# A change to a kernel

A Trainium2 kernel in raw Bass. Each change is traced through the code before it is run; then its result is given, and at the end why.

## The inputs

The reference program's inputs, by name, type and shape:

~~~text
L0_attn_X: float32 [2, 4096, 256]
L0_attn_W_in: float32 [1288, 256]
L0_attn_conv_w: float32 [768, 4]
L0_attn_conv_b: float32 [768]
L0_attn_dt_bias: float32 [8]
L0_attn_A_log: float32 [8]
L0_attn_D: float32 [8]
L0_attn_norm_w: float32 [512]
L0_attn_W_out: float32 [256, 512]
L0_ffn_gate_w: float32 [256, 64]
L0_ffn_shared_gate_w: float32 [256, 1]
L0_ffn_shared_gate_up_w: float32 [256, 1024]
L0_ffn_shared_down_w: float32 [512, 256]
L0_ffn_expert_gate_up_w: float32 [64, 256, 256]
L0_ffn_expert_down_w: float32 [64, 128, 256]
~~~

## The kernel

This version passes the check below. Parts that the changes do not touch are left out, as marked.

~~~python
import numpy as np
import concourse.bass as bass
from concourse import mybir
# ... lines 4 to 9 stand in the diff
AX = mybir.AxisListType
P = 128
NB, LEN, DM = 2, 4096, 256
STEPS = LEN // P
TILES = NB * STEPS
TOK = NB * LEN
KD = DM // P
# ... lines 17 to 23 left out
NE, TOPK, CAP = 64, 8, 128
FI, FS = 128, 512
ROW = DM + NE
NEVER = -3.0e38
class Steps:
    def __init__(self, i, inner=False):
        def at(d):
            return i + d if inner or 0 <= i + d < STEPS else None
        self.cur, self.prev, self.prev2 = at(0), at(-1), at(-2)
# ... lines 33 to 38 stand in the diff
    first, last = 2, STEPS - 5
    for i in range(-2, first):
        iteration(Steps(i))
    with eng.Fori(first, last) as i:
        iteration(Steps(i, inner=True))
    for i in range(last, STEPS + 2):
        iteration(Steps(i))
def build(nc, x_d, w_in_d, conv_w_d, conv_b_d, dt_bias_d, a_log_d, d_d, norm_w_d, w_out_d,
          gate_d, sgate_d, sgu_d, sdown_d, egu_d, edown_d, out_d):
    tokens_d = nc.dram_tensor("token_table", (TOK + CAP, ROW), F32, kind="Internal").ap()
    routed_d = nc.dram_tensor("routed_sum", (TOK + CAP, DM), F32, kind="Internal").ap()
# ... lines 50 to 53 left out
    with ctx:
        def sb(name, shape, dt=F32):
            return ctx.enter_context(nc.sbuf_tensor(name, shape, dt))
        phase = []
        def sem(name):
            if not phase:
                phase.append(ExitStack())
            phase.append(phase[0].enter_context(nc.semaphore(name)))
            return phase[-1]
# ... lines 63 to 75 left out
        def sems(name, n=2):
            return [sem(f"{name}{k}") for k in range(n)]
        x_all = sb("x_all", [P, NB, STEPS, DM])
        counts = sb("counts", [P, STEPS * P])
        shared_tanh = sb("shared_tanh", [P, NB, STEPS])
        identity = sb("identity", [P, P])
        upto = sb("upto", [P, P])
# ... lines 83 to 103 stand in the diff
                                **{k: s for k, s in zip(names[1:], shape[1:])})
            return v
        w_in = view(KD, 2 * DI + 2 * NS + NH)
        w_out = view(KI, DM)
        w_gate = view(KD, NE + 1)
        w_sgate = view(KD)
# ... lines 110 to 145 left out
        logit = view(NB, NE + 1)
        top8 = view(NB, TOPK)
        neg_max = view(NB)
        expd = view(NB, NE)
        rest = view(NB, NE)
# ... lines 151 to 158 stand in the diff
        s_wload = sem("s_wload")
        s_wraw = sem("s_wraw")
        s_zero = sem("s_zero")
        s_fill = sem("s_fill")
        s_alog = sem("s_alog")
        s_prep = sem("s_prep")
        with nc.Block() as block:
# ... lines 166 to 176 left out
            @block.vector
            def _(dve):
# ... lines 179 to 185 stand in the diff
                nc.vector.tensor_copy(w_gate[:, :, NE], w_sgate)
                for k in range(KI):
                    nc.vector.tensor_scalar(w_out[:, k, :], w_out[:, k, :], norm_w[:, k, :], None, ALU.mult)
                nc.vector.tensor_scalar(conv_w, conv_w, 0.5, None, ALU.mult)
                nc.vector.tensor_scalar(conv_b, conv_b, 0.5, None, ALU.mult)
                dve.wait_ge(s_alog, 1)
# ... lines 192 to 202 stand in the diff
                    return v.rearrange("(a n) -> a n", a=1).partition_broadcast(P)
                sp_.dma_start(w_out, w_out_d.rearrange("(k p) m -> p k m", p=P)).then_inc(s_wraw, 16)
# ... lines 205 to 207 left out
                for b in range(NB):
                    sp_.dma_start(a_neg[:, b, :], a_log_d.partition_broadcast(P)).then_inc(s_wraw, 16)
                    sp_.dma_start(dt_bias[:, b, :], dt_bias_d.partition_broadcast(P)).then_inc(s_wload, 16)
                sp_.dma_start(d_skip, d_d.partition_broadcast(P)).then_inc(s_wraw, 16)
                sp_.dma_start(w_in, w_in_d.rearrange("(k p) e -> p k e", p=P)).then_inc(s_wload, 16)
                sp_.dma_start(w_gate[:, :, 0:NE], gate_d.rearrange("(k p) e -> p k e", p=P)).then_inc(s_wload, 16)
# ... lines 214 to 220 left out
                sp_.dma_start(tokens_d[TOK:TOK + CAP, :], zeros[:, 0:ROW]).then_inc(s_fill, 16)
# ... lines 222 to 253 left out
        counts_done, counts_ready, count_kept, tanh_s_done = sem("counts_done"), sem("counts_ready"), sem("count_kept"), sem("tanh_s_done")
        stored_rows, stored_xnt, stored_weights = sem("stored_rows"), sem("stored_xnt"), sem("stored_weights")
        LN, SOFT, ROUTE, TAP = 3, 7, 5, 4
        with nc.Block() as block:
# ... lines 258 to 265 left out
                def iteration(s):
                    if s.far is not None:
                        load(s.far)
                        eng.wait_ge(x_loaded, 16 * s.far + 16)
                    if s.prev is not None:
                        eng.wait_ge(x2_norm_ready, s.prev + 1)
                        for b in range(NB):
                            eng.dma_start(tokens_d[bass.ds(s.prev * P + b * LEN, P), 0:DM],
                                          x2_norm[:, b, :]).then_inc(stored_rows, 16)
                        eng.wait_ge(x2t_ready, s.prev + 1)
                        eng.dma_start(xnt_d[bass.ds(s.prev, 1), :, :].rearrange("o p f -> (o p) f"),
                                      x2t.rearrange("p k b t -> p (k b t)")).then_inc(stored_xnt, 16)
                    if s.prev2 is not None:
                        eng.wait_ge(weights_ready, s.prev2 + 1)
                        for b in range(NB):
                            eng.dma_start(tokens_d[bass.ds(s.prev2 * P + b * LEN, P), DM:ROW],
                                          weights[:, b, :]).then_inc(stored_weights, 16)
# ... lines 283 to 448 left out
            def _(eng):
# ... lines 450 to 468 left out
                def iteration(s):
# ... lines 470 to 515 left out
                    if s.prev2 is not None:
# ... lines 517 to 523 left out
                        nc.scalar.activation(of_step(shared_tanh, s.prev2), logit[:, :, NE], ACT.Tanh,
                                             scale=0.5).then_inc(tanh_s_done, 1)
# ... lines 526 to 541 left out
                    if s.nxt is not None:
# ... lines 543 to 547 left out
                        for b in range(NB):
# ... lines 549 to 551 left out
                            nc.scalar.activation(tanh_z[:, b, :], bank_p[:, b, :], ACT.Tanh,
                                                 scale=0.5).then_inc(tanh_z_ready[b], 1)
# ... lines 554 to 567 left out
            def _(eng):
# ... lines 569 to 591 left out
                def iteration(s):
# ... lines 593 to 626 left out
                    if s.cur is not None:
                        for b in range(NB):
# ... lines 629 to 631 left out
                            tt(decay[:, b], decay[:, b], cb[:, b, :].unsqueeze(1).broadcast_to([P, NH, P]),
                               ALU.mult).then_inc(mix_ready[b], 1)
                    if s.prev2 is not None:
                        eng.wait_ge(expd_ready, s.prev2 + 1)
                        eng.wait_ge(chosen_ready, s.prev2 + 1)
                        tt(picked, expd, chosen[:, :, :], ALU.mult).then_inc(route_link, 1)
                        eng.wait_ge(route_link, ROUTE * s.prev2 + 3)
                        nc.vector.tensor_reduce(top_sum, picked, AX.X, ALU.add).then_inc(route_link, 1)
# ... lines 640 to 644 left out
                        tt(weights, picked, top_inv.unsqueeze(2).broadcast_to([P, NB, NE]), ALU.mult).then_inc(weights_ready, 1)
                        eng.wait_ge(counts_done, s.prev2 + 1)
                    if s.nxt is not None:
                        eng.wait_ge(dt_projected, s.nxt + 1)
# ... lines 649 to 655 stand in the diff
                            eng.wait_ge(softplus, SOFT * s.nxt)
                        tt(sp["x"], bank_w[:, 256:256 + NB * NH].rearrange("p (b h) -> p b h", b=NB), dt_bias,
# ... lines 658 to 664 stand in the diff
                            eng.wait_ge(dt_exp, s.nxt)
                        nc.vector.scalar_tensor_tensor(sp["nabs"], sp["x"], -1.0, sp["x"], ALU.mult, ALU.min).then_inc(softplus, 1)
                    if s.prev is not None:
                        for b in range(NB):
                            eng.wait_ge(squares_ready[b], s.prev + 1)
                        nc.vector.tensor_scalar(eps_o, square_sum, EPS / DI, 4 * EPS * EPS, ALU.mult, ALU.add)
                        eng.wait_ge(o_done, s.prev + 1)
                        stats(st_o, mv_o, [bank_ty[:, 0, b * DM:(b + 1) * DM] for b in range(NB)], o_link, s.prev)
                        tt(ve_o, mv_o[:, :, 1], eps_o, ALU.add).then_inc(o_link, 1)
                    if s.nxt2 is not None:
# ... lines 675 to 679 left out
                        nc.vector.tensor_scalar(ve_x, mv_x[:, :, 1], EPS, None, ALU.add).then_inc(ln1_link, 1)
                    if s.nxt is not None:
# ... lines 682 to 684 left out
                        nc.vector.tensor_scalar(sp["w"], sp["u"], 1.0, None, ALU.add).then_inc(softplus, 1)
# ... lines 686 to 784 left out
            def _(eng):
# ... lines 786 to 792 left out
                def iteration(s):
# ... lines 794 to 811 left out
                    if s.cur is not None:
                        for b in range(NB):
# ... lines 814 to 816 left out
                            tt(state[:, b], state[:, b], per_head(decays[:, 2, b, :]), ALU.mult).then_inc(state_decayed[b], 1)
                        for b in range(NB):
                            eng.wait_ge(inter_ready[b], s.cur + 1)
                            eng.wait_ge(skip_ready[b], s.cur + 1)
                            tt(y[:, b], y[:, b], x_tok[:, b], ALU.add).then_inc(inter_skip[b], 1)
                    if s.nxt is not None:
                        eng.wait_ge(a_ready, s.nxt + 1)
                        for b in range(NB):
                            if s.cur is not None:
                                eng.wait_ge(seg_done[b], s.cur + 1)
                            tt(seg_in[:, b], upto[:, :].unsqueeze(1).broadcast_to([P, NH, P]),
                               sp["a"][:, b, :].unsqueeze(2).broadcast_to([P, NH, P]), ALU.mult).then_inc(seg_in_ready[b], 1)
                    if s.prev is not None:
                        power(rs_2, ve_2, ln2_link, ln2_power, s.prev)
                    if s.cur is not None:
                        for b in range(NB):
                            eng.wait_ge(y_sum[b], s.cur + 1)
                            eng.wait_ge(gate_z_ready[b], s.cur + 1)
                            flat = y[:, b].rearrange("p h d -> p (h d)")
# ... lines 836 to 843 stand in the diff
        first_of = view(NE)
        slot = view(1)
        expert = view(NE)
# ... lines 847 to 851 left out
        rows = view(2, ROW)
        slot_weight = view(2)
        rows_t = view(2, KD, P)
        wgu = view(2, KD, 2 * FI)
        wdown = view(2, DM)
        tanh_e = view(2, P)
# ... lines 858 to 866 stand in the diff
        gather_now = sb("gather_now", [P, 2], U32)
        scatter_now = sb("scatter_now", [P, 2], U32)
        PAIRS = NE // 2
        assert PAIRS == STEPS
        carry_zero, carry_moved, counts_total, ends_kept = sem("carry_zero"), sem("carry_moved"), sem("counts_total"), sem("ends_kept")
        tables_out, ends_in, iotas, place_link, row_ready = sem("tables_out"), sem("ends_in"), sem("iotas"), sem("place_link"), sem("row_ready")
        row_copied, counts_gathered, offset_ready, token_ready = sem("row_copied"), sems("counts_gathered"), sem("offset_ready"), sem("token_ready")
        gather_copied, rows_gathered, scatter_copied, added = sem("gather_copied"), sems("rows_gathered"), sem("scatter_copied"), sem("added")
        rows_turned, rows_t_ready, weight_kept = sem("rows_turned"), sem("rows_t_ready"), sem("weight_kept")
        wgu_loaded, wdown_loaded, xt_loaded = sems("wgu_loaded"), sems("wdown_loaded"), sem("xt_loaded")
# ... lines 877 to 882 stand in the diff
        down_s = bank_s[:, 0, :]
        down_e = bank_s[:, 1, :]
# ... lines 885 to 891 stand in the diff
                iteration(q, True)
            for q in range(hi, last):
                iteration(q, None)
        def has(q, inner):
            return inner or 0 <= q < PAIRS
        with nc.Block() as block:
            @block.sync
            def _(eng):
                eng.wait_ge(carry_zero, 1)
                eng.dma_start(carry[NE:P, :], count_now[0:NE, :]).then_inc(carry_moved, 16)
                eng.wait_ge(counts_total, 1)
                for b in range(NB):
                    eng.dma_start(counts_v[:, b * STEPS:(b + 1) * STEPS, :],
                                  counts[b * NE:(b + 1) * NE, :].rearrange("e (i t) -> e i t", t=P)).then_inc(tables_out, 16)
                eng.wait_ge(iotas, 3)
                eng.dma_start(counts_v[:, TILES, :], past_end[0:NE, :]).then_inc(tables_out, 16)
                eng.wait_ge(ends_kept, 1)
                for b in range(NB):
                    eng.dma_start(ends_d[:, b * STEPS:(b + 1) * STEPS], ends[b * NE:(b + 1) * NE, :]).then_inc(tables_out, 16)
                eng.wait_ge(tables_out, 16 * 5)
                eng.dma_start(all_ends.rearrange("p e i -> p (e i)"),
                              ends_d.rearrange("e i -> (e i)").partition_broadcast(P)).then_inc(ends_in, 16)
                def iteration(q, inner):
                    for m in range(2):
                        if follows(q):
                            eng.wait_ge(up_e_done, q)
# ... lines 918 to 924 stand in the diff
                        if follows(q):
                            eng.wait_ge(down_e_done, q)
                        eng.dma_start(wdown[:, m, :], edown_d[bass.ds(2 * q + m, 1), :, :]
                                      .rearrange("o p f -> (o p) f")).then_inc(wdown_loaded[m], 16)
                pairs(eng, iteration, 0, PAIRS)
            @block.gpsimd
            def _(eng):
# ... lines 932 to 934 left out
                               allow_small_or_imprecise_dtypes=True).then_inc(iotas, 1)
# ... lines 936 to 941 stand in the diff
                        if follows(q + 2):
                            eng.wait_ge(offset_ready, 2 * (q + 2))
                        for m in range(2):
                            last = nc.gpsimd.tensor_copy(row_now[:, m:m + 1], row_of[:, bass.ds(2 * q + (4 + m), 1)])
                        last.then_inc(row_copied, 1)
                        eng.wait_ge(row_copied, q + 3)
                        eng.nop(nofuse=True)
                        for m in range(2):
# ... lines 950 to 989 stand in the diff
                eng.wait_ge(carry_moved, 16)
                nc.vector.tensor_scalar(counts[:, :], counts[:, :], carry, None, ALU.add).then_inc(counts_total, 1)
                eng.wait_ge(counts_total, 1)
                nc.vector.tensor_copy(ends, counts[:, P - 1::P]).then_inc(ends_kept, 1)
# ... lines 994 to 997 left out
                nc.vector.tensor_reduce(chunk_of, all_ends, AX.X, ALU.add).then_inc(place_link, 1)
# ... lines 999 to 1012 stand in the diff
                            eng.wait_ge(out_e_ready, q)
                        for m in range(2):
# ... lines 1015 to 1034 stand in the diff
                        for m in range(2):
                            eng.wait_ge(counts_gathered[m], 16 * (q + 2) + 16)
                            if m:
                                eng.wait_ge(offset_ready, 2 * (q + 2) + 1)
                            nc.vector.tensor_scalar(below, slot_counts[:, m, :], slot, None, ALU.is_le, ALU.add,
                                                    accum_out=offset[:, m:m + 1]).then_inc(offset_ready, 1)
                        eng.wait_ge(offset_ready, 2 * (q + 2) + 2)
                        nc.vector.tensor_tensor(token_of[:, bass.ds(2 * q + 4, 2)], offset, first_of[:, bass.ds(2 * q + 4, 2)],
                                                ALU.add).then_inc(token_ready, 1)
                for q in (-2, -1):
                    iteration(q, None)
                pairs(eng, iteration, 0, PAIRS)
            @block.tensor
# ... lines 1048 to 1059 stand in the diff
                        eng.wait_ge(rows_t_ready, q)
                    for m in range(2):
                        eng.wait_ge(rows_gathered[m], 16 * q + 16)
                        for k in range(KD):
# ... lines 1064 to 1071 stand in the diff
                    for m in range(2):
                        eng.wait_ge(wgu_loaded[m], 16 * q + 16)
                        for f in range(2):
                            for k in range(KD):
                                last = nc.tensor.matmul(up_e[:, (2 * m + f) * P:(2 * m + f + 1) * P],
# ... lines 1077 to 1083 stand in the diff
                    for m in range(2):
                        eng.wait_ge(wdown_loaded[m], 16 * q + 16)
# ... lines 1086 to 1102 stand in the diff
                def tanh_shared(q, c):
                    eng.wait_ge(up_s_done[c], q + 1)
# ... lines 1105 to 1143 stand in the diff
        fve, frs, fshift = view(2, NB * G), view(2, NB * G), view(2, NB * G)
        minus_half_g = view(NB * G)
        routed_loaded, out_stored = sems("routed_loaded"), sems("out_stored")
        f_const, f_link, f_power, f_scale, f_applied, f_ready = sem("f_const"), sem("f_link"), sem("f_power"), sem("f_scale"), sem("f_applied"), sem("f_ready")
# ... lines 1148 to 1156 left out
        with nc.Block() as block:
            @block.sync
            def _(eng):
                def load(i, u):
                    for b in range(NB):
                        eng.dma_start(routed[:, u, b], tokens_of(routed_d, i, u, b)).then_inc(routed_loaded[u], 16)
                load(0, 0)
                load(0, 1)
                def iteration(i):
                    for u in range(2):
                        eng.wait_ge(f_ready, 2 * i + u + 1)
                        for b in range(NB):
                            eng.dma_start(out_d.rearrange("b l d -> (b l) d")[bass.ds((2 * i + u) * (G * P) + b * LEN, G * P), :]
                                          .rearrange("(s p) d -> p s d", p=P),
                                          x_all[:, b, bass.ds((2 * i + u) * G, G), :]).then_inc(out_stored[u], 16)
                        if not (is_number(i) and i == GROUPS // 2 - 1):
                            load(i + 1, u)
# ... lines 1174 to 1179 left out
                def iteration(i):
                    for u in range(2):
                        eng.wait_ge(routed_loaded[u], 32 * i + 32)
                        nc.vector.tensor_tensor(routed[:, u], routed[:, u], rows_of(shared, i, u), ALU.add).then_inc(f_link, 1)
                        eng.wait_ge(f_link, 8 * i + 4 * u + 1)
                        flat = routed[:, u].rearrange("p b s d -> p (b s) d")
                        for n in range(NB * G):
                            last = nc.vector.bn_stats(fst[:, u, n, :], flat[:, n, :])
                        last.then_inc(f_link, 1)
                        eng.wait_ge(f_link, 8 * i + 4 * u + 2)
                        eng.nop(nofuse=True)
                        for n in range(NB * G):
                            last = nc.vector.bn_aggr(fmv[:, u, n, :], fst[:, u, n, :])
                        last.then_inc(f_link, 1)
                        eng.wait_ge(f_link, 8 * i + 4 * u + 3)
                        nc.vector.tensor_scalar(fve[:, u, :], fmv[:, u, :, 1], EPS, None, ALU.add).then_inc(f_link, 1)
                        eng.wait_ge(f_power, 2 * i + u + 1)
                        nc.vector.scalar_tensor_tensor(fshift[:, u, :], fmv[:, u, :, 0], -1.0, frs[:, u, :],
                                                       ALU.mult, ALU.mult).then_inc(f_scale, 1)
# ... lines 1199 to 1201 left out
                def iteration(i):
                    for u in range(2):
                        eng.wait_ge(f_scale, 2 * i + u + 1)
                        flat = routed[:, u].rearrange("p b s d -> p (b s) d")
                        for n in range(NB * G):
                            last = nc.scalar.activation(flat[:, n, :], flat[:, n, :], ACT.Identity,
                                                        bias=fshift[:, u, n:n + 1], scale=frs[:, u, n:n + 1])
                        last.then_inc(f_applied, 1)
# ... lines 1210 to 1213 left out
                def iteration(i):
                    for u in range(2):
                        eng.wait_ge(f_link, 8 * i + 4 * u + 4)
                        nc.gpsimd.tensor_tensor(frs[:, u, :], fve[:, u, :], minus_half_g, ALU.pow).then_inc(f_power, 1)
                        eng.wait_ge(f_applied, 2 * i + u + 1)
                        nc.gpsimd.tensor_tensor(rows_of(x_all, i, u), rows_of(x_all, i, u), routed[:, u],
                                                ALU.add).then_inc(f_ready, 1)
# ... lines 1221 to 1242 left out
~~~

## The check

Each version is built for the chip and then run in the instruction-level simulator with its race detector on. The run must end, and the outputs must be finite and agree with the reference within bounds. A version can fail by a data race, a semaphore race, a deadlock, NaN or inf, wrong values, a read of memory that it has not written, or a refusal by the build. The simulator fills memory that was never written with NaN and refuses most reads of bytes that still belong to an earlier tile. The race detector takes semaphore waits and drains, with what follows from them, as order. Queue order serves between TensorE's matmuls and transposes, except in the row-tile case below; on another engine it does not order a compute instruction's write after an earlier compute instruction's read, whatever the distance. It also counts as data races, when nothing orders them, two engines on one PSUM bank and 32-partition quadrant, reads included; two matmuls from different row tiles of one tiling mode into one bank and quadrant; and two Pool instructions in which different Q7 cores both read or both write the same 16 partitions, the cores being counted from each operand's start partition. A wait on an engine's compute instruction covers its earlier compute instructions. Most reads of SBUF or PSUM bytes last written under another tensor's name are refused, padding included.

## Change 1, to the kernel above

~~~diff
--- before.py
+++ after.py
@@ -4,6 +4,7 @@
 from concourse.alu_op_type import AluOpType as ALU
 from contextlib import ExitStack
 F32 = mybir.dt.float32
+F32R = mybir.dt.float32r
 BF16 = mybir.dt.bfloat16
 U32 = mybir.dt.uint32
 ACT = mybir.ActivationFunctionType
@@ -33,6 +34,8 @@
         self.nxt, self.nxt2, self.far = at(1), at(2), at(5)
 def is_number(j):
     return isinstance(j, int)
+def plain(v):
+    return v.bitcast(F32)
 def follows(step):
     return not is_number(step) or step > 0
 def pipeline(eng, iteration):
@@ -83,21 +86,20 @@
         beyond = sb("beyond", [P, P])
         ones = sb("ones", [P, P])
         upto_bf = sb("upto_bf", [P, P], BF16)
+        count_now = sb("count_now", [P, 1])
         minus_half = sb("minus_half", [P, NB])
-        wsgu = sb("wsgu", [P, KD, 2 * FS])
-        wsdown = sb("wsdown", [P, FS // P, DM])
-        arena = sb("arena", [P, 27000])
         bank_m = ctx.enter_context(nc.psum_tensor("bank_m", [P, 512], F32))
         bank_w = ctx.enter_context(nc.psum_tensor("bank_w", [P, 512], F32))
         bank_ty = ctx.enter_context(nc.psum_tensor("bank_ty", [P, NB, 512], F32))
         bank_p = ctx.enter_context(nc.psum_tensor("bank_p", [P, NB, 512], F32))
         bank_s = ctx.enter_context(nc.psum_tensor("bank_s", [P, 2, 512], F32))
-        used = [0]
+        memory = ExitStack()
+        arena = [memory.enter_context(nc.sbuf_tensor("mamba_arena", [P, 27000], F32)), 0]
         def view(*shape):
             n = int(np.prod(shape))
-            v = arena[:, used[0]:used[0] + n]
-            used[0] += n
-            assert used[0] <= arena.shape[1], used[0]
+            v = arena[0][:, arena[1]:arena[1] + n]
+            arena[1] += n
+            assert arena[1] <= arena[0].shape[1], arena[1]
             names = "abcd"[:len(shape)]
             if len(shape) > 1:
                 v = v.rearrange(f"p ({' '.join(names)}) -> p {' '.join(names)}",
@@ -151,8 +153,7 @@
         picked = view(NB, NE)
         top_sum = view(NB)
         top_inv = view(NB)
-        chosen = sb("chosen", [P, NB, NE], BF16)
-        count_now = view(1)
+        chosen = memory.enter_context(nc.sbuf_tensor("chosen", [P, NB, NE], BF16))
         zeros = tanh_x[:, 0:4, :, :].rearrange("p c b t -> p (c b t)")
         s_mem = sem("s_mem")
         s_sel = sem("s_sel")
@@ -179,7 +180,7 @@
                 nc.vector.memset(zeros, 0.0).then_inc(s_zero, 1)
                 nc.vector.memset(raw[:, :, :, 0:HALO], 0.0)
                 nc.vector.memset(state, 0.0)
-                nc.vector.memset(count_now, 0.0)
+                nc.vector.memset(count_now[:, :], 0.0)
                 dve.wait_ge(s_sel, 3)
                 nc.vector.tensor_copy(upto_bf[:, :], upto[:, :])
                 dve.wait_ge(s_wraw, 16 * 8)
@@ -192,11 +193,9 @@
                 nc.vector.tensor_scalar(a_neg, a_neg, -1.0, None, ALU.mult).then_inc(s_prep, 1)
             @block.scalar
             def _(act):
-                act.dma_start(wsgu[:, :, :], sgu_d.rearrange("(k p) f -> p k f", p=P)).then_inc(s_wload, 16)
-                act.dma_start(wsdown[:, :, :], sdown_d.rearrange("(k p) f -> p k f", p=P)).then_inc(s_wload, 16)
                 act.wait_ge(s_wraw, 16 * 8)
                 nc.scalar.activation(a_neg, a_neg, ACT.Exp).then_inc(s_alog, 1)
-                act.wait_ge(s_wload, 16 * 6)
+                act.wait_ge(s_wload, 16 * 4)
             @block.sync
             def _(sp_):
                 def spread(v, n):
@@ -649,7 +648,7 @@
                     if s.prev2 is not None:
                         if follows(s.prev2):
                             eng.wait_ge(count_kept, s.prev2)
-                        nc.vector.tensor_scalar(counts[:, bass.ds(s.prev2 * P, P)], bank_w[:, 0:P], count_now, None,
+                        nc.vector.tensor_scalar(counts[:, bass.ds(s.prev2 * P, P)], bank_w[:, 0:P], count_now[:, :], None,
                                                 ALU.add).then_inc(counts_ready, 1)
                     if s.nxt is not None:
                         if follows(s.nxt):
@@ -658,7 +657,7 @@
                            ALU.add).then_inc(dt_taken, 1)
                     if s.prev2 is not None:
                         eng.wait_ge(counts_ready, s.prev2 + 1)
-                        nc.vector.tensor_copy(count_now, counts[:, bass.ds(s.prev2 * P + (P - 1), 1)]).then_inc(count_kept, 1)
+                        nc.vector.tensor_copy(count_now[:, :], counts[:, bass.ds(s.prev2 * P + (P - 1), 1)]).then_inc(count_kept, 1)
                     if s.nxt is not None:
                         eng.wait_ge(dt_taken, s.nxt + 1)
                         if follows(s.nxt):
@@ -836,8 +835,11 @@
                             tt(flat, flat, gate_z[:, b, :], ALU.mult).then_inc(y_ready[b], 1)
                 pipeline(eng, iteration)
         end_phase()
-        used[0] = 0
+        memory.close()
+        arena[:] = sb("experts_arena", [P, 21800]), 0
         shared = view(NB, STEPS, DM)
+        wsgu_raw = shared[:, 1, 0:KD * 2 * FS // DM, :].rearrange("p (k a) d -> p k (a d)", k=KD)
+        wsdown_raw = shared[:, 1, KD * 2 * FS // DM:][:, 0:FS // P, :]
         ends = view(STEPS)
         all_ends = shared[:, 0, 0:NE * TILES // DM, :].rearrange("p a (c i) -> p (a c) i", i=TILES)
         chunk_of = view(NE)
@@ -858,9 +860,13 @@
         act_e = view(2, P)
         out_e = view(2, DM)
         xt = view(KD, NB * P)
+        xt_hi, xt_lo = (sb(f"xt_{part}", [P, KD, NB * P], F32R) for part in ("hi", "lo"))
         gate_s = view(NB)
-        tanh_s = view(FS // P, NB * P)
-        act_s = view(FS // P, NB * P)
+        tanh_s = counts[:, 0:FS * NB].rearrange("p (c t) -> p c t", t=NB * P)
+        act_s = counts[:, FS * NB:2 * FS * NB].rearrange("p (c t) -> p c t", t=NB * P)
+        act_hi, act_lo = (sb(f"act_{part}", [P, FS // P, NB * P], F32R) for part in ("hi", "lo"))
+        wsgu_hi, wsgu_lo = (sb(f"wsgu_{part}", [P, KD, 2 * FS], F32R) for part in ("hi", "lo"))
+        wsdown_hi, wsdown_lo = (sb(f"wsdown_{part}", [P, FS // P, DM], F32R) for part in ("hi", "lo"))
         row_of = sb("row_of", [P, NE], U32)
         token_of = sb("token_of", [P, NE], U32)
         row_now = sb("row_now", [P, 2], U32)
@@ -877,6 +883,9 @@
         up_e_done, tanh_e_done, act_e_half, act_e_ready, down_e_done, out_e_ready = (
             sem("up_e_done"), sem("tanh_e_done"), sem("act_e_half"), sem("act_e_ready"), sem("down_e_done"), sem("out_e_ready"))
         up_s_done, tanh_s_ready, act_s_half, act_s_ready = sems("up_s_done", 4), sems("tanh_s_ready", 4), sems("act_s_half", 4), sems("act_s_ready", 4)
+        wsgu_loaded, wsdown_loaded = sem("wsgu_loaded"), sem("wsdown_loaded")
+        sgu_split, sdown_split = sems("sgu_split"), sems("sdown_split")
+        xt_split, act_s_full, act_hi_ready = sems("xt_split"), sems("act_s_full", 4), sems("act_hi_ready", 4)
         down_s_done, gate_s_ready, shared_ready = sem("down_s_done"), sem("gate_s_ready"), sem("shared_ready")
         counts_v = counts_d.rearrange("(i e) t -> e i t", e=NE)
         half_up = [bank_ty[:, 0, :], bank_ty[:, 1, :], bank_p[:, 0, :], bank_p[:, 1, :]]
@@ -885,7 +894,7 @@
         up_e = bank_m[:, :]
         turn_e = bank_w[:, :]
         def pairs(eng, iteration, first, last):
-            lo, hi = max(first, 1), min(last, PAIRS - 2)
+            lo, hi = 2, PAIRS - 2
             for q in range(first, lo):
                 iteration(q, None)
             with eng.Fori(lo, hi) as q:
@@ -918,7 +927,7 @@
                         eng.dma_start(wgu[:, m], egu_d[bass.ds(2 * q + m, 1), :, :]
                                       .rearrange("o (k p) f -> p (o k) f", p=P)).then_inc(wgu_loaded[m], 16)
                     if follows(q):
-                        eng.wait_ge(up_s_done[3], q)
+                        eng.wait_ge(xt_split[1], q)
                     eng.dma_start(xt.rearrange("p k t -> p (k t)"),
                                   xnt_d[bass.ds(q, 1), :, :].rearrange("o p f -> (o p) f")).then_inc(xt_loaded, 16)
                     for m in range(2):
@@ -936,6 +945,34 @@
                 nc.gpsimd.iota(expert, pattern=[[1, NE]], base=0, channel_multiplier=0,
                                allow_small_or_imprecise_dtypes=True).then_inc(iotas, 1)
                 def iteration(q, inner):
+                    if has(q + 1, inner):
+                        eng.wait_ge(token_ready, q + 2)
+                        if follows(q + 1):
+                            eng.wait_ge(rows_gathered[0], 16 * (q + 1))
+                            eng.wait_ge(rows_gathered[1], 16 * (q + 1))
+                        for m in range(2):
+                            last = nc.gpsimd.tensor_copy(gather_now[:, m:m + 1], token_of[:, bass.ds(2 * q + (2 + m), 1)])
+                        last.then_inc(gather_copied, 1)
+                        eng.wait_ge(gather_copied, q + 2)
+                        if follows(q + 1):
+                            eng.wait_ge(rows_turned, q + 1)
+                            eng.wait_ge(weight_kept, q + 1)
+                        eng.nop(nofuse=True)
+                        for m in range(2):
+                            nc.gpsimd.indirect_dma_start(rows[:, m, :], None, tokens_d[:, :],
+                                                         bass.IndirectOffsetOnAxis(gather_now[:, m:m + 1], 0)
+                                                         ).then_inc(rows_gathered[m], 16)
+                    if has(q - 1, inner):
+                        if follows(q - 1):
+                            eng.wait_ge(added, 32 * (q - 1))
+                            eng.nop(nofuse=True)
+                        for m in range(2):
+                            last = nc.gpsimd.tensor_copy(scatter_now[:, m:m + 1], token_of[:, bass.ds(2 * q + (m - 2), 1)])
+                        last.then_inc(scatter_copied, 1)
+                        eng.wait_ge(scatter_copied, q)
+                        eng.wait_ge(out_e_ready, q)
+                        eng.nop(nofuse=True)
+                        add(0)
                     if has(q + 2, inner):
                         if is_number(q) and q == -2:
                             eng.wait_ge(row_ready, 1)
@@ -950,40 +987,17 @@
                             nc.gpsimd.indirect_dma_start(slot_counts[:, m, :], None, counts_d[:, :],
                                                          bass.IndirectOffsetOnAxis(row_now[:, m:m + 1], 0)
                                                          ).then_inc(counts_gathered[m], 16)
-                    if has(q + 1, inner):
-                        eng.wait_ge(token_ready, q + 2)
-                        if follows(q + 1):
-                            eng.wait_ge(rows_gathered[0], 16 * (q + 1))
-                        if follows(q + 1):
-                            eng.wait_ge(rows_gathered[1], 16 * (q + 1))
-                        for m in range(2):
-                            last = nc.gpsimd.tensor_copy(gather_now[:, m:m + 1], token_of[:, bass.ds(2 * q + (2 + m), 1)])
-                        last.then_inc(gather_copied, 1)
-                        eng.wait_ge(gather_copied, q + 2)
-                        if follows(q + 1):
-                            eng.wait_ge(rows_turned, q + 1)
-                        if follows(q + 1):
-                            eng.wait_ge(weight_kept, q + 1)
+                    if has(q - 1, inner):
+                        eng.wait_ge(added, 32 * (q - 1) + 16)
                         eng.nop(nofuse=True)
-                        for m in range(2):
-                            nc.gpsimd.indirect_dma_start(rows[:, m, :], None, tokens_d[:, :],
-                                                         bass.IndirectOffsetOnAxis(gather_now[:, m:m + 1], 0)
-                                                         ).then_inc(rows_gathered[m], 16)
-                    if has(q, inner):
-                        for m in range(2):
-                            last = nc.gpsimd.tensor_copy(scatter_now[:, m:m + 1], token_of[:, bass.ds(2 * q + m, 1)])
-                        last.then_inc(scatter_copied, 1)
-                        eng.wait_ge(scatter_copied, q + 1)
-                        eng.wait_ge(out_e_ready, q + 1)
-                        eng.nop(nofuse=True)
-                        for m in range(2):
-                            nc.gpsimd.indirect_dma_start(routed_d[:, :], bass.IndirectOffsetOnAxis(scatter_now[:, m:m + 1], 0),
-                                                         out_e[:, m, :], None, compute_op=ALU.add).then_inc(added, 16)
-                            eng.wait_ge(added, 32 * q + 16 * (m + 1))
-                            eng.nop(nofuse=True)
+                        add(1)
+                def add(m):
+                    nc.gpsimd.indirect_dma_start(routed_d[:, :], bass.IndirectOffsetOnAxis(scatter_now[:, m:m + 1], 0),
+                                                 out_e[:, m, :], None, compute_op=ALU.add).then_inc(added, 16)
                 for q in (-2, -1):
                     iteration(q, None)
-                pairs(eng, iteration, 0, PAIRS)
+                pairs(eng, iteration, 0, PAIRS + 1)
+                eng.wait_ge(added, 32 * PAIRS)
             @block.vector
             def _(eng):
                 nc.vector.memset(carry, 0.0).then_inc(carry_zero, 1)
@@ -999,14 +1013,27 @@
                 eng.wait_ge(place_link, 2)
                 nc.vector.tensor_scalar(first_of, chunk_of, float(P), None, ALU.mult)
                 nc.vector.scalar_tensor_tensor(row_of[:, :], chunk_of, float(NE), expert, ALU.mult, ALU.add).then_inc(row_ready, 1)
+                eng.wait_ge(sgu_split[0], 1)
+                nc.vector.tensor_tensor(wsgu_lo[:, :, :], wsgu_raw, plain(wsgu_hi[:, :, :]), ALU.subtract).then_inc(sgu_split[1], 1)
+                eng.wait_ge(sdown_split[0], 1)
+                nc.vector.tensor_tensor(wsdown_lo[:, :, :], wsdown_raw, plain(wsdown_hi[:, :, :]), ALU.subtract).then_inc(sdown_split[1], 1)
+                def activate_shared(q, c):
+                    eng.wait_ge(tanh_s_ready[c], q + 1)
+                    if follows(q):
+                        eng.wait_ge(act_hi_ready[c], q)
+                    nc.vector.scalar_tensor_tensor(act_s[:, c], tanh_s[:, c], 1.0, half_up[c][:, 0:256],
+                                                   ALU.add, ALU.mult).then_inc(act_s_half[c], 1)
+                    eng.wait_ge(act_s_half[c], q + 1)
+                    nc.vector.tensor_tensor(act_s[:, c], act_s[:, c], half_up[c][:, 256:512],
+                                            ALU.mult).then_inc(act_s_full[c], 1)
+                def low_shared(q, c):
+                    eng.wait_ge(act_hi_ready[c], q + 1)
+                    if follows(q):
+                        eng.wait_ge(down_s_done, q)
+                    nc.vector.tensor_tensor(act_lo[:, c], act_s[:, c], plain(act_hi[:, c]),
+                                            ALU.subtract).then_inc(act_s_ready[c], 1)
                 def iteration(q, inner):
                     if has(q, inner):
-                        eng.wait_ge(up_e_done, q + 1)
-                        eng.wait_ge(tanh_e_done, q + 1)
-                        if follows(q):
-                            eng.wait_ge(down_e_done, q)
-                        up = up_e.rearrange("p (m f j) -> p m f j", m=2, f=2)
-                        nc.vector.scalar_tensor_tensor(act_e, tanh_e, 1.0, up[:, :, 0, :], ALU.add, ALU.mult).then_inc(act_e_half, 1)
                         for m in range(2):
                             eng.wait_ge(rows_gathered[m], 16 * q + 16)
                         if follows(q):
@@ -1015,20 +1042,27 @@
                             last = nc.vector.tensor_scalar(slot_weight[:, m:m + 1],
                                                            rows[:, m, bass.ds(2 * q + (DM + m), 1)], 0.5, None, ALU.mult)
                         last.then_inc(weight_kept, 1)
-                        eng.wait_ge(act_e_half, q + 1)
-                        nc.vector.tensor_tensor(act_e, act_e, up[:, :, 1, :], ALU.mult).then_inc(act_e_ready, 1)
                         if follows(q):
                             eng.wait_ge(shared_ready, q)
                         nc.vector.tensor_scalar(gate_s, of_step(shared_tanh, q), 1.0, 0.25, ALU.add, ALU.mult).then_inc(gate_s_ready, 1)
-                        for c in range(FS // P):
-                            eng.wait_ge(tanh_s_ready[c], q + 1)
-                            if follows(q):
-                                eng.wait_ge(down_s_done, q)
-                            nc.vector.scalar_tensor_tensor(act_s[:, c], tanh_s[:, c], 1.0, half_up[c][:, 0:256],
-                                                           ALU.add, ALU.mult).then_inc(act_s_half[c], 1)
-                            eng.wait_ge(act_s_half[c], q + 1)
-                            nc.vector.tensor_tensor(act_s[:, c], act_s[:, c], half_up[c][:, 256:512],
-                                                    ALU.mult).then_inc(act_s_ready[c], 1)
+                        activate_shared(q, 0)
+                        for c in range(1, FS // P):
+                            activate_shared(q, c)
+                            low_shared(q, c - 1)
+                        low_shared(q, FS // P - 1)
+                        eng.wait_ge(up_e_done, q + 1)
+                        eng.wait_ge(tanh_e_done, q + 1)
+                        if follows(q):
+                            eng.wait_ge(down_e_done, q)
+                        up = up_e.rearrange("p (m f j) -> p m f j", m=2, f=2)
+                        nc.vector.scalar_tensor_tensor(act_e, tanh_e, 1.0, up[:, :, 0, :], ALU.add, ALU.mult).then_inc(act_e_half, 1)
+                        eng.wait_ge(act_e_half, q + 1)
+                        nc.vector.tensor_tensor(act_e, act_e, up[:, :, 1, :], ALU.mult).then_inc(act_e_ready, 1)
+                    if has(q + 1, inner):
+                        eng.wait_ge(xt_split[0], q + 2)
+                        if follows(q + 1):
+                            eng.wait_ge(up_s_done[3], q + 1)
+                        nc.vector.tensor_tensor(xt_lo[:, :, :], xt, plain(xt_hi[:, :, :]), ALU.subtract).then_inc(xt_split[1], 1)
                     if has(q + 2, inner):
                         if follows(q + 2):
                             eng.wait_ge(token_ready, q + 2)
@@ -1048,12 +1082,14 @@
             def _(eng):
                 def up_shared(q, c):
                     if follows(q):
-                        eng.wait_ge(act_s_ready[c], q)
+                        eng.wait_ge(act_s_full[c], q)
                     for f in range(2):
-                        for k in range(KD):
+                        columns = slice(f * FS + c * P, f * FS + (c + 1) * P)
+                        parts = [(w, x, k) for k in range(KD) for w, x in ((wsgu_hi, xt_hi), (wsgu_hi, xt_lo), (wsgu_lo, xt_hi))]
+                        for n, (w, x, k) in enumerate(parts):
                             last = nc.tensor.matmul(half_up[c][:, f * 256:(f + 1) * 256],
-                                                    wsgu[:, k, f * FS + c * P:f * FS + (c + 1) * P], xt[:, k, :],
-                                                    start=k == 0, stop=k == KD - 1)
+                                                    w[:, k, columns], x[:, k, :],
+                                                    start=n == 0, stop=n == len(parts) - 1)
                     last.then_inc(up_s_done[c], 1)
                 def iteration(q, inner):
                     if follows(q):
@@ -1064,8 +1100,12 @@
                             last = nc.tensor.transpose(turn_e[:, (m * KD + k) * P:(m * KD + k + 1) * P],
                                                        rows[:, m, k * P:(k + 1) * P], identity[:, :])
                     last.then_inc(rows_turned, 1)
-                    eng.wait_ge(xt_loaded, 16 * q + 16)
-                    up_shared(q, 0)
+                    if is_number(q) and q == 0:
+                        eng.wait_ge(sgu_split[1], 1)
+                        eng.wait_ge(sdown_split[1], 1)
+                    eng.wait_ge(xt_split[1], q + 1)
+                    for c in range(FS // P):
+                        up_shared(q, c)
                     eng.wait_ge(rows_t_ready, q + 1)
                     if follows(q):
                         eng.wait_ge(act_e_ready, q)
@@ -1077,7 +1117,16 @@
                                                         wgu[:, m, k, f * FI:(f + 1) * FI], rows_t[:, m, k, :],
                                                         start=k == 0, stop=k == KD - 1)
                     last.then_inc(up_e_done, 1)
-                    up_shared(q, 1)
+                    if follows(q):
+                        eng.wait_ge(shared_ready, q)
+                    for b in range(NB):
+                        for c in range(FS // P):
+                            if b == 0:
+                                eng.wait_ge(act_s_ready[c], q + 1)
+                            for n, (x, w) in enumerate(((act_hi, wsdown_hi), (act_hi, wsdown_lo), (act_lo, wsdown_hi))):
+                                last = nc.tensor.matmul(down_s[:, b * DM:(b + 1) * DM], x[:, c, b * P:(b + 1) * P],
+                                                        w[:, c, :], start=c + n == 0, stop=c == FS // P - 1 and n == 2)
+                    last.then_inc(down_s_done, 1)
                     eng.wait_ge(act_e_ready, q + 1)
                     if follows(q):
                         eng.wait_ge(out_e_ready, q)
@@ -1086,17 +1135,6 @@
                         last = nc.tensor.matmul(down_e[:, m * DM:(m + 1) * DM], act_e[:, m, :], wdown[:, m, :],
                                                 start=True, stop=True)
                     last.then_inc(down_e_done, 1)
-                    up_shared(q, 2)
-                    up_shared(q, 3)
-                    for c in range(FS // P):
-                        eng.wait_ge(act_s_ready[c], q + 1)
-                    if follows(q):
-                        eng.wait_ge(shared_ready, q)
-                    for b in range(NB):
-                        for c in range(FS // P):
-                            last = nc.tensor.matmul(down_s[:, b * DM:(b + 1) * DM], act_s[:, c, b * P:(b + 1) * P],
-                                                    wsdown[:, c, :], start=c == 0, stop=c == FS // P - 1)
-                    last.then_inc(down_s_done, 1)
                 pairs(eng, iteration, 0, PAIRS)
             @block.scalar
             def _(eng):
@@ -1105,39 +1143,64 @@
                     if follows(q):
                         eng.wait_ge(act_s_half[c], q)
                     nc.scalar.activation(tanh_s[:, c], half_up[c][:, 0:256], ACT.Tanh, scale=0.5).then_inc(tanh_s_ready[c], 1)
+                def high_shared(q, c):
+                    eng.wait_ge(act_s_full[c], q + 1)
+                    if follows(q):
+                        eng.wait_ge(down_s_done, q)
+                    nc.scalar.activation(act_hi[:, c], act_s[:, c], ACT.Copy).then_inc(act_hi_ready[c], 1)
+                eng.dma_start(wsgu_raw, sgu_d.rearrange("(k p) f -> p k f", p=P)).then_inc(wsgu_loaded, 16)
+                eng.dma_start(wsdown_raw, sdown_d.rearrange("(k p) f -> p k f", p=P)).then_inc(wsdown_loaded, 16)
+                eng.wait_ge(wsgu_loaded, 16)
+                nc.scalar.activation(wsgu_hi[:, :, :], wsgu_raw, ACT.Copy).then_inc(sgu_split[0], 1)
+                eng.wait_ge(wsdown_loaded, 16)
+                nc.scalar.activation(wsdown_hi[:, :, :], wsdown_raw, ACT.Copy).then_inc(sdown_split[0], 1)
+                eng.wait_ge(tables_out, 16 * 5)
                 def iteration(q, inner):
-                    eng.wait_ge(rows_turned, q + 1)
-                    if follows(q):
-                        eng.wait_ge(up_e_done, q)
-                    nc.scalar.activation(rows_t.rearrange("p m k j -> p (m k j)"), turn_e, ACT.Copy).then_inc(rows_t_ready, 1)
-                    tanh_shared(q, 0)
-                    eng.wait_ge(up_e_done, q + 1)
-                    if follows(q):
-                        eng.wait_ge(act_e_half, q)
-                    nc.scalar.activation(tanh_e, up_e.rearrange("p (m f j) -> p m f j", m=2, f=2)[:, :, 0, :], ACT.Tanh,
-                                         scale=0.5).then_inc(tanh_e_done, 1)
-                    tanh_shared(q, 1)
-                    eng.wait_ge(down_e_done, q + 1)
-                    eng.wait_ge(weight_kept, q + 1)
-                    if follows(q):
-                        eng.wait_ge(added, 32 * q)
-                    for m in range(2):
-                        last = nc.scalar.activation(out_e[:, m, :], down_e[:, m * DM:(m + 1) * DM], ACT.Copy,
-                                                    scale=slot_weight[:, m:m + 1])
-                    last.then_inc(out_e_ready, 1)
-                    tanh_shared(q, 2)
-                    tanh_shared(q, 3)
-                    eng.wait_ge(down_s_done, q + 1)
-                    eng.wait_ge(gate_s_ready, q + 1)
-                    for b in range(NB):
-                        out = shared[:, b, q, :] if is_number(q) else shared[:, b, bass.ds(q, 1), :].rearrange("p o d -> p (o d)")
-                        last = nc.scalar.activation(out, down_s[:, b * DM:(b + 1) * DM], ACT.Copy, scale=gate_s[:, b:b + 1])
-                    last.then_inc(shared_ready, 1)
+                    if has(q, inner):
+                        eng.wait_ge(rows_turned, q + 1)
+                        if follows(q):
+                            eng.wait_ge(up_e_done, q)
+                        nc.scalar.activation(rows_t.rearrange("p m k j -> p (m k j)"), turn_e, ACT.Copy).then_inc(rows_t_ready, 1)
+                        tanh_shared(q, 0)
+                        for c in range(1, FS // P):
+                            tanh_shared(q, c)
+                            high_shared(q, c - 1)
+                        high_shared(q, FS // P - 1)
+                        eng.wait_ge(up_e_done, q + 1)
+                        if follows(q):
+                            eng.wait_ge(act_e_half, q)
+                        nc.scalar.activation(tanh_e, up_e.rearrange("p (m f j) -> p m f j", m=2, f=2)[:, :, 0, :], ACT.Tanh,
+                                             scale=0.5).then_inc(tanh_e_done, 1)
+                    if has(q + 1, inner):
+                        eng.wait_ge(xt_loaded, 16 * (q + 1) + 16)
+                        if follows(q + 1):
+                            eng.wait_ge(up_s_done[3], q + 1)
+                            eng.wait_ge(xt_split[1], q + 1)
+                        nc.scalar.activation(xt_hi[:, :, :], xt, ACT.Copy).then_inc(xt_split[0], 1)
+                    if has(q, inner):
+                        eng.wait_ge(down_s_done, q + 1)
+                        eng.wait_ge(gate_s_ready, q + 1)
+                        if is_number(q) and q == 0:
+                            eng.wait_ge(sgu_split[1], 1)
+                            eng.wait_ge(sdown_split[1], 1)
+                        for b in range(NB):
+                            out = shared[:, b, q, :] if is_number(q) else shared[:, b, bass.ds(q, 1), :].rearrange("p o d -> p (o d)")
+                            last = nc.scalar.activation(out, down_s[:, b * DM:(b + 1) * DM], ACT.Copy, scale=gate_s[:, b:b + 1])
+                        last.then_inc(shared_ready, 1)
+                        eng.wait_ge(down_e_done, q + 1)
+                        eng.wait_ge(weight_kept, q + 1)
+                        if follows(q):
+                            eng.wait_ge(added, 32 * q)
+                        for m in range(2):
+                            last = nc.scalar.activation(out_e[:, m, :], down_e[:, m * DM:(m + 1) * DM], ACT.Copy,
+                                                        scale=slot_weight[:, m:m + 1])
+                        last.then_inc(out_e_ready, 1)
+                iteration(-1, None)
                 pairs(eng, iteration, 0, PAIRS)
         end_phase()
         G = 2
         GROUPS = STEPS // G
-        used[0] = NB * STEPS * DM
+        arena[1] = NB * STEPS * DM
         routed = view(2, NB, G, DM)
         fst = view(2, NB * G, 6)
         fmv = view(2, NB * G, 2)
~~~

### Trace

1. The diff in order.
 - `F32R`, `plain(v)`: a float32r dtype and a bitcast back to F32.
 - Allocation: `count_now` becomes its own tensor; `wsgu`, `wsdown` and the shared arena go; `mamba_arena` (27000 floats) and `chosen` sit on the `memory` stack.
 - Weight load: two ACT DMAs go, and the `s_wload` wait drops from 16*6 to 16*4.
 - Experts: `experts_arena` (21800 floats); raw weights inside `shared`; `tanh_s`, `act_s` inside `counts`; eight F32R tensors; sixteen new semaphores.
 - `pairs`: the loop runs 2 to 30. Sync: the `xt` wait moves to `xt_split[1]`.
 - Pool: gather first, the scatter one pair late, `PAIRS + 1` trips.
 - DVE, PE, ACT: reordered, with hi/lo splits and three matmuls per product.
 - Final phase: `arena[1]` is reset.

2. `s_wload`: the printed DMAs left are two `dt_bias`, `w_in` and `w_gate`, so 4*16 = 64. This matches the new wait.

3. Space in the expert phase, bytes per partition. `x_all` 65536, `counts` 16384, `shared_tanh` 256, four [P,P] 2048, `upto_bf` 256, `count_now` and `minus_half` 12: 84492. `experts_arena` 87200 gives 171692. `xt` pair 4096, `act` pair 8192, `wsgu` pair 16384, `wsdown` pair 8192: 208556. The U32 tiles add 536: 209092. The Trainium skill gives about 208 KiB usable. The margin is about 3700 bytes, and rounding of some twenty printed tensors to 32 bytes adds only hundreds. The mamba phase has 84492 + 108000 + 256. Both fit as printed.

4. Arena contents: `shared` 16384, the printed small views through `gate_s` bring it to 20837, leaving 963 floats for the omitted lines 847-851. Those hold at least `carry`, the slot counts and `below`; two 128-float rows for `slot_counts` and one for `below` are 384. No overflow shows. The final phase needs 16384 + 2048 plus under 200.

5. Does any experts read reach bytes last written as `mamba_arena`? `count_now`, `shared_tanh`, `counts`, `identity` have their own tensors. `rows`, `wgu`, `wdown`, `xt` are filled whole by DMA; `carry` by memset; the raw weights by ACT's DMAs. The printed reads are covered.

6. Raw weights: `wsgu_raw` is b=1 steps 0 to 7, `wsdown_raw` b=1 steps 8 to 11, while `all_ends` is b=0 steps 0 to 15. They are disjoint. ACT waits `wsgu_loaded`, writes hi, and raises `sgu_split[0]`; DVE subtracts and raises `sgu_split[1]`. Could the first write of `shared` hit an unfinished read? ACT at q=0 waits both second splits. These follow DVE's reduction of `all_ends` and ACT's own raw reads, since DVE waited for them. Because `lo = 2`, q=0 is a Python number and these waits are emitted. PE waits both too.

7. `counts` reuse: columns 0-1023 hold `tanh_s`, 1024-2047 `act_s`. ACT waits `tables_out` 80, which is five DMAs: two counts, `past_end`, two `ends`. The `ends` DMAs wait `ends_kept`, so DVE's strided read is finished as well. DVE's first `act_s` write waits `tanh_s_ready`, hence follows it. Reads stay under the name `counts`.

8. `act_s` across trips: DVE's write at q must follow its own read in `low_shared(q-1,c)`, which queue order does not supply. That read raises `act_s_ready[c]` to q; PE waits it before down_s of q-1; PE then issues `up_shared(q,c)`; `up_s_done[c]` leads to ACT's tanh and `tanh_s_ready[c]` q+1, which DVE awaits. ACT's read is covered by `act_hi_ready[c]` q. Writes of `act_hi` and `act_lo` both wait `down_s_done` q, and PE's wait on `act_s_ready` puts DVE's hi read before that.

9. `xt` chain. ACT `iteration(-1)` waits `xt_loaded` 16 and raises `xt_split[0]` to 1. DVE q=-1 waits 1 (q+2) and raises `xt_split[1]` to 1. PE q=0 waits 1. Sync loads step 1 after `xt_split[1]` reaches 1, so both readers of `xt` are done. At q=0 ACT writes `xt_hi` for step 1 after `up_s_done[3]` 1 and `xt_split[1]` 1; DVE writes `xt_lo` after `up_s_done[3]` 1. A middle trip q=10 uses 16*12 loaded and 11. At q=31 `has(32)` is false, leaving 32 steps in all.

10. PSUM. `half_up[c]` is written only after `act_s_full[c]` q, DVE's final read, which itself followed ACT's. `up_e` waits `act_e_ready`, `turn_e` waits `rows_t_ready`. `down_s` is bank_s 0 and waits `shared_ready`; `down_e` is bank_s 1 and waits `out_e_ready`. So ACT may read one while PE writes the other. Each group starts once and finishes before its bank neighbour starts; as the Trainium skill says, `first_mm` clears bits and not data, so the finished half survives.

11. Pool. At q=1: gather pair 2 waits `token_ready` 3, `rows_turned` 2, `weight_kept` 2; scatter pair 0 waits `scatter_copied` 1 and `out_e_ready` 1; add(0) takes `added` to 16, awaited before add(1), 32. At q=2 the wait is 32 before `scatter_now` changes. At q=32: 992, 1008, 1024, then the closing wait of 1024. Only one accumulate is in flight, so no wait can be met by mixed increments. ACT at q waits `added` 32*q before rewriting `out_e`. `add` is defined before the first call.

12. Deadlock? At q=0 ACT runs tanh0, tanh1, high0, tanh2, high1, tanh3, high2, high3. DVE runs activate0, activate1, low0, activate2, low1 and so on: high0 needs activate0, low0 needs high0, activate2 needs tanh2. PE's four up_shared and up_e need nothing later. DVE's `token_ready` 3 ends q=0 and needs `xt_hi` of step 1, which needs Sync past `up_e_done` 1. Pool q=2 needs `rows_turned` 3, which needs PE q=1 finished: it needs `out_e_ready` 1 only. ACT q=1 needs `added` 32, from Pool q=1, which needs `out_e_ready` 1 from ACT q=0. The chain descends in q, with no cycle. Before the loop ACT splits the weights ahead of its `tables_out` wait, and DVE's `ends` comes before its split wait.

13. Operands. Both matmul inputs are F32R with 128 stationary columns, 256 moving columns and F32 PSUM output; every F32R tile is written by ACT or DVE in that dtype, and DVE reads it through `plain`. hi·hi + hi·lo + lo·hi omits only lo·lo, so precision holds if the F32R write rounds. The Trainium skill does not say how float32r rounds; that is the residual doubt.

14. Forecast: no fault was found. The riskiest access is ACT's overwrite of `shared` b=1 over the raw weights, closed by `eng.wait_ge(sdown_split[1], 1)` at q=0; next is the `act_s` self-overwrite of step 8. The remaining risks are float32r rules and the space margin. A pass is expected.

Verdict before the run: it passes the check (chance of passing: 82 in 100).

### Result

The version passed the check.

## Why change 1 passed

A near version failed with a data race:

~~~text
RaceCondition: Single-core race (core 0)
WRITE(wsgu_hi) without proper synchronization with prior op READ(mamba_arena) that updates carry_moved to 16, but this WRITE only waited on carry_moved >= 0. The prior op is SDMA packets on HWDGE queue of SP (qSPDynamicHW) engines 0,1,2,3,4,5,6,7,8,9,10,11,12,13,14,15 (#207 on engine 0).
Prior Instruction I-3868 :  SP DMACopy wait:S[carry_zero]>=1 out=[dt.float32@experts_arena_set+1411937:[[21800, 64], [1, 1]]] in=[dt.float32@mamba_arena_set+26844:[[27000, 64], [1, 1]]] queue=qSPDynamicHW mode=Copy oob_is_err=True cce_op=AluOpType.bypass single_packet=False ant_dge_precooked=False  update:S[carry_moved]+=16
[cut]
~~~

From that version to this one:

~~~diff
--- before.py
+++ after.py
@@ -87,4 +87,5 @@
         ones = sb("ones", [P, P])
         upto_bf = sb("upto_bf", [P, P], BF16)
+        count_now = sb("count_now", [P, 1])
         minus_half = sb("minus_half", [P, NB])
         bank_m = ctx.enter_context(nc.psum_tensor("bank_m", [P, 512], F32))
@@ -154,5 +155,4 @@
         top_inv = view(NB)
         chosen = memory.enter_context(nc.sbuf_tensor("chosen", [P, NB, NE], BF16))
-        count_now = view(1)
         zeros = tanh_x[:, 0:4, :, :].rearrange("p c b t -> p (c b t)")
         s_mem = sem("s_mem")
@@ -181,5 +181,5 @@
                 nc.vector.memset(raw[:, :, :, 0:HALO], 0.0)
                 nc.vector.memset(state, 0.0)
-                nc.vector.memset(count_now, 0.0)
+                nc.vector.memset(count_now[:, :], 0.0)
                 dve.wait_ge(s_sel, 3)
                 nc.vector.tensor_copy(upto_bf[:, :], upto[:, :])
@@ -649,5 +649,5 @@
                         if follows(s.prev2):
                             eng.wait_ge(count_kept, s.prev2)
-                        nc.vector.tensor_scalar(counts[:, bass.ds(s.prev2 * P, P)], bank_w[:, 0:P], count_now, None,
+                        nc.vector.tensor_scalar(counts[:, bass.ds(s.prev2 * P, P)], bank_w[:, 0:P], count_now[:, :], None,
                                                 ALU.add).then_inc(counts_ready, 1)
                     if s.nxt is not None:
@@ -658,5 +658,5 @@
                     if s.prev2 is not None:
                         eng.wait_ge(counts_ready, s.prev2 + 1)
-                        nc.vector.tensor_copy(count_now, counts[:, bass.ds(s.prev2 * P + (P - 1), 1)]).then_inc(count_kept, 1)
+                        nc.vector.tensor_copy(count_now[:, :], counts[:, bass.ds(s.prev2 * P + (P - 1), 1)]).then_inc(count_kept, 1)
                     if s.nxt is not None:
                         eng.wait_ge(dt_taken, s.nxt + 1)
~~~

The place closest to breaking is `eng.dma_start(carry[NE:P, :], count_now[0:NE, :])`. SP issues it early in the expert phase, after `memory.close()` has returned the mamba bytes. The passing version keeps `count_now = sb("count_now", [P, 1])`, outside `memory`, so no expert tensor takes those bytes.

The near version had `count_now = view(1)`. The message shows that DMA reading `mamba_arena_set+26844` and a `WRITE(wsgu_hi)` that waited for `carry_moved >= 0`, which is no wait. The writer is likely ACT's `nc.scalar.activation(wsgu_hi[:, :, :], wsgu_raw, ACT.Copy)`; before it ACT waits `wsgu_loaded`, not `carry_moved`.

The offsets agree, if the allocation is unpadded and in printed order. The view lies 26844*4 = 107376 bytes past the arena start; `wsgu_hi` covers 87200 + 4096 + 8192 = 99488 up to 107680.

In the kernel before the change, `view(1)` shared one arena with the expert views. Those printed reach 20837 + 2048 = 22885 floats, likely short of 26844, so nothing overwrote it.

The deciding rule is the check's: only waits and drains, with what follows from them, order accesses of different engines. The Trainium skill likewise calls unsynchronised access a hazard. A chip run of either version: not run.

The trace in hindsight. The forecast was right. Step 5 came nearest: it notes that `count_now` has its own tensor, but only against reads of stale bytes. It does not ask which expert write could land on a byte that a DMA still reads. Step 14 therefore ranks the raw weights in `shared` first and misses the carry DMA.

Step 12 is false in "it needs `out_e_ready` 1 only": PE at q=1 also waits `rows_gathered[m]` 32, `xt_split[1]` 2, `shared_ready` 1 and `act_e_ready` 2, among others. No cycle follows from these.

Steps 3 and 4 recount correctly as printed; the omitted views were partly guessed. The pass settles the space margin and, for the simulator, that the outputs with the float32r splits of step 13 agree with the reference within bounds.

To carry over. When a change frees an arena and lets the next phase's tensors take its bytes, list each old view that the next phase still reads, DMA sources included. Require either its own lasting tensor or that waits or drains, with what follows from them, order every new tensor's write over those bytes after that read.
